# A change to a kernel

A Trainium2 kernel in raw Bass. Each change is traced through the code before it is run; then its result is given, and at the end why.

## The inputs

From the reference program:

~~~python
kernel_name = 'mk_conv_seq_d4_conv_nhwc768_r4_a6371a'
~~~

The reference program's inputs, by name, type and shape:

~~~text
x: float32 [4, 16, 16, 192]
L0_conv_norm1_g: float32 [192]
L0_conv_norm1_b: float32 [192]
L0_conv_qkv_w: float32 [192, 576]
L0_conv_qkv_b: float32 [576]
L0_conv_proj_w: float32 [192, 192]
L0_conv_proj_b: float32 [192]
L0_conv_rel_pos_h: float32 [27, 16]
L0_conv_rel_pos_w: float32 [27, 16]
L0_conv_norm2_g: float32 [192]
L0_conv_norm2_b: float32 [192]
L0_conv_mlp_w1: float32 [192, 768]
L0_conv_mlp_b1: float32 [768]
L0_conv_mlp_w2: float32 [768, 192]
L0_conv_mlp_b2: float32 [192]
L1_conv_wq: float32 [192, 576]
L1_conv_bq: float32 [576]
L1_conv_wk: float32 [192, 576]
L1_conv_bk: float32 [576]
L1_conv_wv: float32 [192, 576]
L1_conv_bv: float32 [576]
L1_conv_rel_pos_0: float32 [31, 48]
L1_conv_rel_pos_1: float32 [31, 48]
L1_conv_wo: float32 [576, 192]
L1_conv_bo: float32 [192]
L1_conv_ln1_scale: float32 [192]
L1_conv_ln1_offset: float32 [192]
L1_conv_ln2_scale: float32 [192]
L1_conv_ln2_offset: float32 [192]
L1_conv_w1: float32 [192, 768]
L1_conv_b1: float32 [768]
L1_conv_w2: float32 [768, 192]
L1_conv_b2: float32 [192]
L2_conv_g1: float32 [192]
L2_conv_beta1: float32 [192]
L2_conv_w_qkv: float32 [192, 576]
L2_conv_b_qkv: float32 [576]
L2_conv_w_proj: float32 [192, 192]
L2_conv_b_proj: float32 [192]
L2_conv_rel_pos_h: float32 [27, 16]
L2_conv_rel_pos_w: float32 [27, 16]
L2_conv_g2: float32 [192]
L2_conv_beta2: float32 [192]
L2_conv_w_fc1: float32 [192, 768]
L2_conv_b_fc1: float32 [768]
L2_conv_w_fc2: float32 [768, 192]
L2_conv_b_fc2: float32 [192]
L3_conv_w1: float32 [2, 8, 24, 24]
L3_conv_b1: float32 [2, 8, 24]
L3_conv_w2: float32 [2, 8, 24, 24]
L3_conv_b2: float32 [2, 8, 24]
~~~

## The kernel

This version passes the check below. Parts that the changes do not touch are left out, as marked.

~~~python
from contextlib import ExitStack
import numpy as np
import concourse.bass as bass
from concourse import mybir
F32 = mybir.dt.float32
F32R = mybir.dt.float32r
ALU = mybir.AluOpType
ACT = mybir.ActivationFunctionType
AX = mybir.AxisListType
NB, IMG, C = 4, 16, 192
TOK = IMG * IMG
NT = NB * TOK
TILES = NT // 128
CK = C // 2
HEADS, HALF = 12, 6
FF = 4 * C
FM = FF // 128
BIG = 2.0 ** 100
EDGE = 14
INNER = EDGE * EDGE
HALF_IN = INNER // 2
RIGHT = IMG * (IMG - EDGE)
BORDER = IMG * IMG - INNER
EDGES = 2 * BORDER
FIRST_EDGE = NB * INNER
PAD_KEYS = INNER - (IMG - EDGE) ** 2
FIRST_PAD = FIRST_EDGE + EDGES
PROBS = 2 * FIRST_EDGE + 2 * EDGES + 4 * EDGES
WINDOWS = 6
FREQ = IMG // 2 + 1
MODES = IMG * FREQ
MT = MODES // 2
NBLK, BS = 8, C // 8
SHRINK = 0.01
class Layer:
    def __init__(self, index, head_dim, window, eps, gelu):
        self.index, self.hd, self.win, self.eps, self.gelu = index, head_dim, window, eps, gelu
        self.pads = IMG % window != 0
        self.dim = HEADS * head_dim
        self.scale = head_dim ** -0.5
        self.per_chunk = CK // head_dim
        self.chunks = HEADS // self.per_chunk
        self.slot = 32 if head_dim == 16 else 64
        self.vcol = 32 if head_dim == 16 else 49
        self.per_group = 128 // self.slot
        self.groups = HEADS // self.per_group
        self.rel = 2 * window - 1
        self.npad = PAD_KEYS if self.pads else 0
        self.keys = NT + self.npad
        self.pc = self.npad // 2
        self.vtiles = 2 * NB + 2 if self.pads else TILES
        self.tiles = 1 if head_dim == 16 else 2
        self.ring = 6 if head_dim == 16 else 4
        parts = 2 if self.tiles == 1 else 1
        self.rel_row = 3 * head_dim if self.tiles == 1 else head_dim
        self.mask_row = self.rel_row + 2 * parts * window
        self.max_row = self.mask_row + (WINDOWS + 2 if self.pads else 0)
        self.rows = self.max_row + 2
        self.depth = (self.rows,) if self.tiles == 1 else (2 * head_dim + 2 * window, self.rows)
        self.aug_dmas = 3 if self.tiles == 1 else 6
        self.score_banks, self.unit_banks = ((2, 3, 4), (5,)) if self.tiles == 1 else ((2, 3), (4, 5))
        self.units = 6 if self.pads else 4
        self.pv_heads = 4 if self.pads else 2
        self.pv_steps = 5 if self.pads else 4
        self.max_units = 6 if self.pads else 4
        self.max_rows = 120 if self.pads else 128
        self.max_cols = 20 if self.pads else 16
        self.max_dmas = 2 if self.pads else 1
        self.per_pair = 4 if self.tiles == 1 else 8
LAYERS = [Layer(0, 16, 14, 1e-5, ACT.Gelu), Layer(1, 48, 16, 1e-5, ACT.Gelu_apprx_tanh),
          Layer(2, 16, 14, 1e-6, ACT.Gelu)]
def border():
    right = [(y, x, 0 if y < EDGE else 2) for y in range(IMG) for x in range(EDGE, IMG)]
    return right + [(y, x, 1) for y in range(EDGE, IMG) for x in range(EDGE)]
def key_constants(L):
    w, parts = L.win, 2 if L.tiles == 1 else 1
    n = L.keys if L.pads else TOK
    hot = np.zeros((w, parts, 2, n), np.float32)
    masks = np.zeros((WINDOWS + 2 if L.pads else 0, n), np.float32)
    ones = np.ones((2, n), np.float32)
    def place(j, kh, kw):
        hot[w - 1 - kh, :, 0, j] = 1
        hot[w - 1 - kw, :, 1, j] = 1
    if not L.pads:
        for j in range(TOK):
            place(j, *divmod(j, IMG))
        hot = hot.transpose(2, 0, 1, 3)
        return np.ascontiguousarray(np.concatenate([hot.reshape(-1, n), masks, ones]))
    for j in range(FIRST_EDGE):
        place(j, *divmod(j % INNER, w))
    for b in range(NB):
        for i, (y, x, window) in enumerate(border()):
            j = edge_keys(b // 2).start + b % 2 * BORDER + i
            place(j, y % w, x % w)
            masks[b % 2 * 3 + window, j] = 1
    j = FIRST_PAD
    real = IMG - w
    for kh in range(w):
        for kw in range(w):
            if kh < real and kw < real:
                continue
            place(j, kh, kw)
            if kw < real:
                masks[WINDOWS, j] = 1
            elif kh < real:
                masks[WINDOWS + 1, j] = 1
            j += 1
    return np.ascontiguousarray(np.concatenate([hot.reshape(-1, n), masks, ones]))
def query_masks():
    m = np.zeros((WINDOWS + 2, NT), np.float32)
    for b in range(NB):
        for i, (_, _, window) in enumerate(border()):
            j = edge_queries(b // 2).start + b % 2 * BORDER + i
            m[:WINDOWS, j] = -BIG
            m[b % 2 * 3 + window, j] = 0
            m[WINDOWS, j] = -BIG if window == 0 else 0
            m[WINDOWS + 1, j] = -BIG if window == 1 else 0
    return m
def edge_queries(k):
    return slice(FIRST_EDGE + k * EDGES, FIRST_EDGE + (k + 1) * EDGES)
def edge_keys(k):
    at = FIRST_EDGE + k * (EDGES + PAD_KEYS)
    return slice(at, at + EDGES)
def inner_keys(b, part=None):
    if part is None:
        return slice(b * INNER, (b + 1) * INNER)
    return slice(b * INNER + part * HALF_IN, b * INNER + (part + 1) * HALF_IN)
def pad_keys_of(pc):
    half = PAD_KEYS // 2
    return slice(FIRST_PAD + pc * half, FIRST_PAD + (pc + 1) * half)
def fourier():
    pos = np.arange(IMG)
    h, w, kh, kw = np.meshgrid(pos, pos, pos, np.arange(FREQ), indexing="ij")
    ang = 2 * np.pi * ((h * kh + w * kw) % IMG) / IMG
    cos, sin = np.cos(ang).reshape(TOK, MODES) / IMG, np.sin(ang).reshape(TOK, MODES) / IMG
    weight = np.tile(np.where((np.arange(FREQ) == 0) | (np.arange(FREQ) == FREQ - 1), 1.0, 2.0), IMG)
    fwd = np.concatenate([cos, -sin], 1)
    inv = np.stack([(cos * weight).T, (-sin * weight).T])
    fwd = fwd.reshape(2, 128, 2 * MODES).transpose(1, 0, 2)
    inv = inv.reshape(2, 2, MT, TOK).transpose(2, 1, 0, 3)
    return np.ascontiguousarray(fwd, np.float32), np.ascontiguousarray(inv, np.float32)
class Count:
    def __init__(self, nc, ctx, name, per_layer, step=1):
        self.sem = ctx.enter_context(nc.semaphore(name))
        self.base = [sum(per_layer[:i]) for i in range(len(per_layer) + 1)]
        self.step = step
    def at(self, layer, i):
        return self.sem, self.step * (self.base[layer] + i + 1)
SLOTS = max(L.ring for L in LAYERS)
MAX_BANK, TR_BANK, O_BANK = (0, 1), 5, (6, 7)
def alternate(main, extra):
    taken = 0
    for i, step in enumerate(main):
        yield step, False
        while taken * len(main) < (i + 1) * len(extra):
            yield extra[taken], True
            taken += 1
def spread(main, extra):
    return [step for step, _ in alternate(main, extra)] if main else extra
def chunk_units(c):
    return [(kind, c, u) for kind in ("q", "k", "rh", "rw") for u in range(2)]
def first_chunk(L, heads):
    early = [("q", 0, 0)] if L.pads else [("q", 0, 0), ("k", 0, 0)]
    out = [(*unit, 4 + k) for k, unit in enumerate(early)]
    out.append(("turn", 0, 1, 2))
    for k, unit in enumerate(u for u in chunk_units(0) if u not in early):
        out.append((*unit, k % 4))
        if L.pads and unit == ("q", 0, 1):
            out.append(("split", 0, 0, 0))
    out += [("aug", h, 0, 0) for h in range(heads)]
    return out + [("v", t, 0, 4 + 2 * (t % 2)) for t in range(L.vtiles)]
# ... lines 172 to 222 left out
def whole_attention(L):
# ... lines 224 to 237 left out
    def lay_out_heads():
        while waiting and waiting[0] < ready and waiting[0] - L.ring < scored:
            out.append(("aug", waiting.pop(0), 0, 0))
    finished = []
# ... lines 242 to 252 left out
        for k, part in enumerate(finished):
# ... lines 254 to 274 left out
    out += finished
    assert not units and not waiting
    return out
def attention_steps(L):
# ... lines 279 to 297 left out
def all_steps():
    for L in LAYERS:
        for step, i, u, bank in attention_steps(L):
            if step in ("next_ln", "next_turn"):
                yield LAYERS[L.index + 1], step[5:], i, u, bank
            else:
                yield L, step, i, u, bank
def build(nc, io, out):
    with ExitStack() as ctx:
        _build(nc, ctx, io, out)
def _build(nc, ctx, io, out):
    def sb(where, name, shape, dt=F32):
        return where.enter_context(nc.sbuf_tensor(name, shape, dt))
    def count(name, per_layer, step=1):
        return Count(nc, ctx, name, per_layer, step)
    X = sb(ctx, "X", [128, TILES, C])
    XNOS = sb(ctx, "XNOS", [128, TILES * C])
    XN = XNOS[:, :].rearrange("p (t c) -> p t c", t=TILES)
    OS = XNOS[:, 0:NT].rearrange("p (k t) -> p k t", k=2)
    XT = sb(ctx, "XT", [CK, 2, NT])
    IDN = sb(ctx, "IDN", [128, 128])
    STAT = sb(ctx, "STAT", [128, TILES, 6])
    MV = sb(ctx, "MV", [128, TILES, 2])
    STD = sb(ctx, "STD", [128, TILES])
    RSTD = sb(ctx, "RSTD", [128, TILES])
    EPS = sb(ctx, "EPS", [128, 2])
    WQKV = sb(ctx, "WQKV", [CK, 2, 3 * max(L.dim for L in LAYERS)])
    COL = [sb(ctx, f"COL{L.index}", [128, 8 + 2 * L.chunks + FM]) for L in LAYERS]
    SKB = [sb(ctx, f"SKB{L.index}", [CK, L.chunks]) for L in LAYERS]
    VB = [sb(ctx, f"VB{L.index}", [128, L.dim]) for L in LAYERS]
    B2 = [sb(ctx, f"B2_{L.index}", [128, C]) for L in LAYERS]
    RB = [sb(ctx, f"RB{L.index}", [CK, 2, L.rel, L.per_chunk]) for L in LAYERS]
    PS = ctx.enter_context(nc.psum_tensor("PS", [128, 8, 512], F32))
    mem = []
    for L in LAYERS:
# ... lines 333 to 335 left out
        m["WP"] = sb(frame, f"WP{n}", [128, L.groups, C])
        attn = ExitStack()
        rw = L.per_chunk * L.win
        m["OT"] = sb(attn, f"OT{n}", [128, L.groups, NT])
        m["REL"] = sb(attn, f"REL{n}", [rw, 2, 2, NT] if L.tiles == 1 else [2 * rw, 2, NT], F32R)
        m["QHL"] = sb(attn, f"QHL{n}", [CK, 3 if L.pads else 2, NT], F32R)
        m["KHL"] = sb(attn, f"KHL{n}", [CK, 3 if L.pads else 2, L.keys], F32R)
        m["QA"] = sb(attn, f"QA{n}", [max(L.depth), L.tiles, L.ring, NT], F32R)
        m["KA"] = sb(attn, f"KA{n}", [max(L.depth), L.tiles, L.ring, L.keys], F32R)
        if L.pads:
            m["q"] = XNOS[0:CK, 0:NT]
            m["k"] = m["OT"][0:CK, :, :].rearrange("p g t -> p (g t)")[:, 0:L.keys]
            m["PT"] = sb(attn, f"PT{n}", [EDGES, 4, PROBS])
            m["XP"] = m["PT"][0:CK, 2:4, 0:NT]
            m["KC"], m["QM"] = m["PT"][0:L.rows - L.rel_row, 0, 0:L.keys], m["PT"][0:WINDOWS + 2, 1, 0:NT]
            m["BV"] = sb(attn, f"BV{n}", [L.pc, HEADS, L.slot])
        else:
            m["q"] = sb(attn, f"QD{n}", [CK, NT])[:, :]
            m["k"] = sb(attn, f"KD{n}", [CK, NT])[:, :]
            m["PT"] = sb(attn, f"PT{n}", [128, 2, 2, NT])
            m["KC"] = sb(attn, f"KC{n}", [L.rows - L.rel_row, TOK])[:, :]
        m["NM"] = sb(attn, f"NM{n}", [L.max_rows, 2, L.max_cols // 2])
        m["HL"] = sb(attn, f"HL{n}", [L.max_rows, 2, L.max_cols], F32R)
        m["NR"] = sb(attn, f"NR{n}", [L.max_cols, 2, L.max_rows], F32R)
        m["V"] = sb(attn, f"V{n}", [128, L.vtiles, HEADS * L.vcol + L.slot - L.vcol])
        m["SUMS"] = sb(attn, f"SUMS{n}", [128, 2, L.per_group * NT // 128])
        attn.close()
        m["HT"] = sb(frame, f"HT{n}", [128, FM, NT])
        m["W1"] = sb(frame, f"W1_{n}", [CK, 2, FF])
        m["W2"] = sb(frame, f"W2_{n}", [128, FM, C])
# ... lines 366 to 368 left out
    spectral.enter_context(nc.sbuf_tensor("under_mlp", [128, 11000], F32))
    FW = sb(spectral, "FW", [128, 2, 2 * MODES])
    GI = sb(spectral, "GI", [MT, 2, 2, TOK])
    WS = sb(spectral, "WS", [CK, 2, 2, 2, CK])
# ... lines 373 to 376 left out
    XF = sb(spectral, "XF", [CK, 2, 2, NB * MODES])
    O1 = sb(spectral, "O1", [CK, 2, 2, NB * MODES])
    O2 = sb(spectral, "O2", [MT, 2, NB, 2, 2, CK])
    SH = sb(spectral, "SH", [MT, 2, 2, 2 * C])
    Y = sb(spectral, "Y", [128, TILES, C])
    spectral.close()
    def per(f):
        return [f(L) for L in LAYERS] + [0]
    dve_step = ctx.enter_context(nc.semaphore("dve_step"))
    x_in = [count(f"x_in{half}", [1, 0, 0, 0], 16) for half in range(2)]
    first_in = count("first_in", [3, 0, 0, 0], 16)
    const_in = count("const_in", [4 * 3 - 1, 0, 0, 0], 16)
    wqkv_in = count("wqkv_in", [1, 1, 1, 0], 16)
    wp_in = count("wp_in", [1, 1, 1, 0], 16)
    mlp_in = count("mlp_in", [2, 2, 2, 0], 16)
    masks_in = count("masks_in", per(lambda L: 2 if L.pads else 1), 16)
    spectral_in = count("spectral_in", [0, 0, 0, 5], 16)
    const_rows = per(lambda L: L.ring * 2)
    aug_const = count("aug_const", const_rows, 16)
    xp_done = count("xp_done", per(lambda L: 2 if L.pads else 0))
    hl_zero = count("hl_zero", [1, 1, 1, 0])
    v_ones = count("v_ones", [1, 1, 1, 0])
    pad_values = count("pad_values", per(lambda L: 1 if L.pads else 0))
    pad_keys = count("pad_keys", per(lambda L: L.chunks if L.pads else 0))
    skb_done = count("skb_done", [1, 1, 1, 0])
    mean_var = count("mean_var", [4, 4, 4, 0])
    std_done = count("std_done", [4, 4, 4, 0])
    xn_done = count("xn_done", [2 * TILES] * 3 + [0])
    xt_psum = count("xt_psum", [8, 8, 8, 0])
    xt_done = count("xt_done", [8, 8, 8, 0])
    v_psum = count("v_psum", per(lambda L: L.vtiles))
    v_done = count("v_done", per(lambda L: L.vtiles))
    two = per(lambda L: 2 * L.chunks)
    psum_of = {kind: count(kind + "_psum", two) for kind in ("q", "k", "rh", "rw")}
    q_done, k_done = count("q_done", two), count("k_done", two)
    rh_done, rw_done = count("rh_done", two), count("rw_done", two)
    rh_hi_done, rw_hi_done = count("rh_hi_done", two), count("rw_hi_done", two)
    one = per(lambda L: L.chunks)
    q_hi, q_lo, k_hi, k_lo = (count(x, one) for x in ("q_hi", "q_lo", "k_hi", "k_lo"))
    aug_in = [count(f"aug_in{r}", per(lambda L: L.aug_dmas * len(range(r, HEADS, L.ring)) * (r < L.ring)), 16)
              for r in range(SLOTS)]
    max_psum = count("max_psum", per(lambda L: HEADS * L.max_units))
    max_done = count("max_done", per(lambda L: HEADS * L.max_units))
    max_hi, max_lo = count("max_hi", [HEADS] * 3 + [0]), count("max_lo", [HEADS] * 3 + [0])
# ... lines 421 to 448 left out
    def aug_at(L, h):
        return aug_in[h % L.ring].at(L.index, (h // L.ring + 1) * L.aug_dmas - 1)
    def max_row_at(L, h):
        return max_row_in[h % 2].at(L.index, (h // 2 + 1) * L.max_dmas - 1)
    def chunk_read(L, c):
        return [aug_at(L, h) for h in range(c * L.per_chunk, (c + 1) * L.per_chunk)]
    def inverses(L, g):
        return io["inverses"][g * L.per_group:(g + 1) * L.per_group, :]
    def values(L, t, h):
        return mem[L.index]["V"][0:v_rows(L, t), t, h * L.vcol:h * L.vcol + L.slot]
    def image(ap):
        return ap.rearrange("r (b y x) -> r b y x", b=NB, y=IMG)
    def by_window(ap, b=NB):
        first = b * INNER
        edges = ap[:, first:first + b * BORDER].rearrange("r (b e) -> r b e", b=b)
        return (ap[:, 0:first].rearrange("r (b y x) -> r b y x", b=b, y=EDGE),
                edges[:, :, 0:RIGHT].rearrange("r b (y x) -> r b y x", y=IMG),
                edges[:, :, RIGHT:].rearrange("r b (y x) -> r b y x", x=EDGE))
    def by_place(ap):
        return ap[:, :, 0:EDGE, 0:EDGE], ap[:, :, :, EDGE:], ap[:, :, EDGE:, 0:EDGE]
    def rel_views(L, m, step, u, bank, low):
        axis, rows = int(step == "rw"), L.per_chunk * L.win
        if L.tiles == 2:
            p = slice(axis * rows, (axis + 1) * rows)
            tile, part = image(m["REL"][p, low, :]), slice(8 * u, 8 * u + 8)
            if step == "rh":
                return [(tile[:, :, part, :], PS[p, bank, :].rearrange("r (y b x) -> r b y x", b=NB, y=8))]
            return [(tile[:, :, :, part], PS[p, bank, :].rearrange("r (x b y) -> r b y x", b=NB, x=8))]
        inner, right, bottom = by_window(m["REL"][:, low, axis, :])
        if step == "rh":
            src = PS[0:rows, bank, :].rearrange("r (y b x) -> r b y x", b=NB, y=8)
            if u == 0:
                return [(inner[:, :, 0:8, :], src[:, :, :, 0:EDGE]), (right[:, :, 0:8, :], src[:, :, :, EDGE:])]
            return [(inner[:, :, 8:, :], src[:, :, 0:EDGE - 8, 0:EDGE]), (right[:, :, 8:, :], src[:, :, :, EDGE:]),
                    (bottom, src[:, :, EDGE - 8:, 0:EDGE])]
        src = PS[0:rows, bank, :].rearrange("r (x b y) -> r b y x", b=NB, x=8)
        if u == 0:
            return [(inner[:, :, :, 0:8], src[:, :, 0:EDGE, :]), (bottom[:, :, :, 0:8], src[:, :, EDGE:, :])]
        return [(inner[:, :, :, 8:], src[:, :, 0:EDGE, 0:EDGE - 8]), (right, src[:, :, :, EDGE - 8:]),
                (bottom[:, :, :, 8:], src[:, :, EDGE:, 0:EDGE - 8])]
    def v_rows(L, t):
        return 128 if not L.pads else HALF_IN if t < 2 * NB else EDGES
    def raw(ap):
        return ap.bitcast(F32) if ap.dtype == F32R else ap
    block = ctx.enter_context(nc.Block())
    @block.sync
    def _(sp):
        for tiles in (slice(0, TILES // 2), slice(TILES // 2, TILES)):
            sp.dma_start(X[:, tiles, :], io["x"].rearrange("(t p) c -> p t c", p=128)[:, tiles, :])\
                .then_inc(x_in[tiles.start > 0].sem, 16)
        for dst, src in ((IDN[:, :], io["idn"]), (EPS[:, :], io["eps"]), (COL[0][:, :], io["col0"])):
            sp.dma_start(dst, src).then_inc(first_in.sem, 16)
        def load_wqkv(n):
            sp.dma_start(WQKV[:, :, 0:3 * LAYERS[n].dim], io[f"wqkv{n}"]).then_inc(wqkv_in.sem, 16)
        def load_constants(L):
            n, m = L.index, mem[L.index]
            rows = L.rows - L.rel_row
            sp.dma_start(m["KC"], io[f"kc{n}"]).then_inc(masks_in.sem, 16)
            if L.pads:
                sp.dma_start(m["QM"], io["qm"]).then_inc(masks_in.sem, 16)
            sp.wait_ge(*masks_in.at(n, 1 if L.pads else 0))
            for s in range(L.ring):
                if L.pads:
                    sp.dma_start(raw(m["KA"][L.rel_row:L.rows, 0, s, :]), m["KC"]).then_inc(aug_const.sem, 16)
                    sp.dma_start(raw(m["QA"][L.mask_row:L.max_row, 0, s, :]), m["QM"]).then_inc(aug_const.sem, 16)
                else:
                    for tile, row, size in ((1, L.rel_row, rows), (0, 2 * L.hd, 2 * L.win)):
                        kdst = raw(m["KA"][row:row + size, tile, s, :])
                        sp.dma_start(kdst.rearrange("r (b t) -> r b t", b=NB),
                                     m["KC"][0:size, :].unsqueeze(1).broadcast_to([size, NB, TOK]))\
                            .then_inc(aug_const.sem, 16)
        def load_proj(n):
            sp.dma_start(mem[n]["WP"][:, :, :], io[f"wp{n}"]).then_inc(wp_in.sem, 16)
        load_wqkv(0)
        for L in LAYERS:
            n = L.index
            for dst, src in ((RB[n][:, :, :, :], io[f"rb{n}"]), (VB[n][:, :], io[f"vb{n}"].partition_broadcast(128)),
                             (B2[n][:, :], io[f"b2_{n}"].partition_broadcast(128)),
                             (COL[n][:, :], io[f"col{n}"]))[:3 if n == 0 else 4]:
                sp.dma_start(dst, src).then_inc(const_in.sem, 16)
        load_proj(0)
        load_constants(LAYERS[0])
        for L, step, h, u, bank in all_steps():
            n, m = L.index, mem[L.index]
            if step == "aug":
                s, c, i = h % L.ring, h // L.per_chunk, h % L.per_chunk
                if h >= L.ring:
                    sp.wait_ge(*scores_psum.at(n, L.units * (h - L.ring + 1) - 1))
                hd, end = L.hd, L.tiles - 1
                mine = slice(i, None, L.per_chunk)
# ... lines 539 to 544 left out
                for dst, src in moves:
                    sp.dma_start(raw(dst), raw(src)).then_inc(aug_in[s].sem, 16)
                sp.wait_ge(*k_lo.at(n, c))
                if L.pads:
# ... lines 549 to 552 left out
                for dst, src in moves:
                    sp.dma_start(raw(dst), raw(src)).then_inc(aug_in[s].sem, 16)
                sp.wait_ge(*rh_done.at(n, 2 * c + 1))
                sp.wait_ge(*rw_done.at(n, 2 * c + 1))
# ... lines 557 to 562 left out
                for dst, src in moves:
                    sp.dma_start(raw(dst), raw(src)).then_inc(aug_in[s].sem, 16)
            elif step == "maxT":
                s, p = h % L.ring, h % 2
                row = m["QA"][L.max_row:L.rows, L.tiles - 1, s, :]
# ... lines 568 to 573 left out
                for dst, src in moves:
                    sp.dma_start(raw(dst), raw(src)).then_inc(max_row_in[p].sem, 16)
            elif step == "weights":
                for wait in chunk_read(L, L.chunks - 1):
# ... lines 578 to 599 left out
            elif step == "ln" and h == 1 and u == 1:
# ... lines 601 to 606 left out
                else:
                    load_constants(LAYERS[n + 1])
            elif step == "down" and h == TILES - 1 and n + 1 < len(LAYERS):
                sp.wait_ge(*x_end.at(n, TILES - 1))
                load_proj(n + 1)
        for half in range(2):
            t = TILES // 2
            sp.wait_ge(*y_done.at(3, (half + 1) * t - 1))
            sp.dma_start(out[half * t * 128:(half + 1) * t * 128, :].rearrange("(t p) c -> p t c", p=128),
                         Y[:, half * t:(half + 1) * t, :]).then_inc(y_out.sem, 16)
        sp.wait_ge(*y_out.at(3, 1))
    @block.gpsimd
    def _(pool):
        def prepare(L):
            n, m = L.index, mem[L.index]
            if n:
                pool.wait_ge(*x_mid.at(n - 1, TILES - 1))
            nc.gpsimd.memset(m["HL"][:, :, :].bitcast(F32), 0.0).then_inc(hl_zero.sem, 1)
            v = m["V"][:, :, 0:HEADS * L.vcol].rearrange("p t (h d) -> p t h d", h=HEADS)
            for t in range(L.vtiles):
                if L.vcol > L.hd + 1:
                    nc.gpsimd.memset(v[:, t, :, L.hd + 1:], 0.0)
                if L.slot > L.vcol:
                    nc.gpsimd.memset(m["V"][:, t, HEADS * L.vcol:], 0.0)
                ins = nc.gpsimd.memset(v[:, t, :, L.hd:L.hd + 1], 1.0)
            ins.then_inc(v_ones.sem, 1)
            if L.pads:
                pool.wait_ge(*const_in.at(0, 10))
                nc.gpsimd.memset(m["BV"][:, :, L.hd + 1:], 0.0)
                nc.gpsimd.memset(m["BV"][:, :, L.hd:L.hd + 1], 1.0)
                nc.gpsimd.tensor_copy(m["BV"][:, :, 0:L.hd],
                                      VB[n][0:L.pc, :].rearrange("p (h d) -> p h d", h=HEADS))\
                    .then_inc(pad_values.sem, 1)
        prepare(LAYERS[0])
        for L, step, i, u, bank in all_steps():
            n, m = L.index, mem[L.index]
            if step in ("q", "k") and u == 1 and not (L.pads and step == "q"):
                part, done, hi_done, lo_done = (m["QHL"], q_done, q_hi, q_lo) if step == "q" else \
                    (m["KHL"], k_done, k_hi, k_lo)
                if i:
                    for wait in chunk_read(L, i - 1):
                        pool.wait_ge(*wait)
                pool.wait_ge(*done.at(n, 2 * i + 1))
                if L.pads:
                    pool.wait_ge(*pad_keys.at(n, i))
                nc.gpsimd.tensor_copy(part[:, 0, :], m[step]).then_inc(hi_done.sem, 1)
                pool.wait_ge(*hi_done.at(n, i))
                if L.pads:
                    nc.gpsimd.tensor_copy(part[:, 1, :], part[:, 0, :].bitcast(F32))
                nc.gpsimd.tensor_tensor(part[:, 2 if L.pads else 1, :], m[step], part[:, 0, :].bitcast(F32),
                                        ALU.subtract).then_inc(lo_done.sem, 1)
            elif step == "turn" and i == 0 and L.pads:
                pool.wait_ge(*xt_done.at(n, 2 * u + 1))
                for k in range(2):
                    for dst, src in zip(by_window(m["XP"][:, k, :]), by_place(image(XT[:, k, :]))):
                        ins = nc.gpsimd.tensor_copy(dst[:, 2 * u:2 * u + 2], src[:, 2 * u:2 * u + 2])
                ins.then_inc(xp_done.sem, 1)
            elif step == "divide":
                pool.wait_ge(*inv_in.at(n, i))
                for k in range(2):
                    o = m["OT"][:, i, k * 512:(k + 1) * 512]
                    nc.gpsimd.tensor_tensor(o, OS[:, k, :], o, ALU.mult).then_inc(o_done.sem, 1)
            elif step == "ln" and i == 1:
                pool.wait_ge(*xn_done.at(n, TILES + 4 * u + 3))
                for t in range(4 * u, 4 * u + 4):
                    ins = nc.gpsimd.tensor_tensor(X[:, t, :], X[:, t, :], B2[n][:, :], ALU.add)
                ins.then_inc(x_biased.sem, 1)
            elif step == "down" and i == 0 and n + 1 < len(LAYERS):
                prepare(LAYERS[n + 1])
        pool.wait_ge(*spectral_in.at(3, 4))
        nc.gpsimd.tensor_scalar(W1N[:, :, :], WS[:, 0, :, 1, :], -1.0, None, ALU.mult).then_inc(w_prep.sem, 1)
        nc.gpsimd.tensor_copy(W2S[:, :, 0, :, :], WS[:, 1, :, :, :])
        nc.gpsimd.tensor_copy(W2S[:, :, 1, 1, :], WS[:, 1, :, 0, :]).then_inc(w_prep.sem, 1)
        nc.gpsimd.tensor_scalar(W2S[:, :, 1, 0, :], WS[:, 1, :, 1, :], -1.0, None, ALU.mult).then_inc(w_prep.sem, 1)
        for u in range(8):
            pool.wait_ge(*s2_biased.at(3, u))
            if u >= 2:
                pool.wait_ge(*s2_done.at(3, u - 2))
            nc.gpsimd.tensor_scalar(SH[:, 1, u % 2, :], SH[:, 0, u % 2, :], SHRINK, -SHRINK, ALU.min, ALU.max)\
                .then_inc(s2_clamped.sem, 1)
    @block.scalar
    def _(act):
        act.wait_ge(*first_in.at(0, 2))
        for L, step, i, u, bank in all_steps():
            n, m = L.index, mem[L.index]
            if step == "ln":
                s, tiles = i, slice(4 * u, 4 * u + 4)
                e = 1 if L.eps == 1e-6 else 0
                act.wait_ge(*mean_var.at(n, 2 * s + u))
                nc.scalar.activation(STD[:, tiles], MV[:, tiles, 1], ACT.Sqrt, bias=EPS[:, e:e + 1])\
                    .then_inc(std_done.sem, 1)
            elif step == "turn":
                s = i
                g = COL[n][0:CK, 4 * s:4 * s + 4]
                for k in range(2):
                    act.wait_ge(*xt_psum.at(n, 4 * s + 2 * u + k))
                    nc.scalar.activation(XT[:, k, u * 512:(u + 1) * 512], PS[0:CK, bank + k, :], ACT.Identity,
                                         scale=g[:, k:k + 1], bias=g[:, 2 + k:3 + k]).then_inc(xt_done.sem, 1)
            elif step in ("q", "k"):
                if i and u == 0:
                    act.wait_ge(*psum_of["rw"].at(n, 2 * (i - 1) + 1))
                    act.wait_ge(*(q_lo if step == "q" else k_lo).at(n, i - 1))
                act.wait_ge(*psum_of[step].at(n, 2 * i + u))
                dst = m[step][:, u * 512:(u + 1) * 512]
                if step == "q":
                    nc.scalar.activation(dst, PS[0:CK, bank, :], ACT.Identity, bias=COL[n][0:CK, 8 + i:9 + i])\
                        .then_inc(q_done.sem, 1)
                else:
                    if i == 0 and u == 0:
                        act.wait_ge(*skb_done.at(n, 0))
                    pieces = [(dst, PS[0:CK, bank, :])]
                    if L.pads and u == 1:
# ... lines 719 to 724 left out
            elif step in ("rh", "rw"):
                act.wait_ge(*psum_of[step].at(n, 2 * i + u))
                if i and u == 0:
                    for wait in chunk_read(L, i - 1):
                        act.wait_ge(*wait)
                for dst, src in rel_views(L, m, step, u, bank, 0):
                    ins = nc.scalar.activation(dst, src, ACT.Copy)
                ins.then_inc((rh_hi_done if step == "rh" else rw_hi_done).sem, 1)
            elif step == "scores":
                h, k = i, u
                j = L.units * h + k
                bank = L.score_banks[j % len(L.score_banks)]
                if L.pads:
                    if h >= 4:
                        act.wait_ge(*pv_done.at(n, L.pv_steps * ((h - 4) // L.pv_heads) + min(k, 4)))
                    size, at, wide = ((HALF_IN, 2 * k * INNER, 2 * INNER) if k < 4 else
                                      (EDGES, 2 * FIRST_EDGE, 2 * EDGES) if k == 4 else
                                      (L.pc, 2 * FIRST_EDGE + 2 * EDGES, 4 * EDGES))
                    dst, src = m["PT"][0:size, h % 4, at:at + wide], PS[0:size, bank, 0:wide]
                else:
                    if h >= 2:
                        act.wait_ge(*pv_done.at(n, L.pv_steps * (h // 2 - 1) + 2 * (k // 2) + 1))
                    dst, src = m["PT"][:, h % 2, k % 2, (k // 2) * 512:(k // 2 + 1) * 512], PS[:, bank, :]
                act.wait_ge(*scores_psum.at(n, j))
                nc.scalar.activation(dst, src, ACT.Exp).then_inc(probs_done.sem, 1)
            elif step == "copy_o":
                act.wait_ge(*pv_done.at(n, (i + 1) * L.per_group // L.pv_heads * L.pv_steps - 1))
                if i:
                    act.wait_ge(*o_done.at(n, 2 * i - 1))
                elif L.pads:
                    act.wait_ge(*q_lo.at(n, L.chunks - 1))
                for k in range(2):
                    pieces = [(OS[:, k, :], PS[:, O_BANK[k], :])]
# ... lines 758 to 763 left out
            elif step == "gelu":
                j = FM * u + i
                act.wait_ge(*up_psum.at(n, j))
                b1 = 8 + 2 * L.chunks + i
                nc.scalar.activation(m["HT"][:, i, u * 512:(u + 1) * 512], PS[:, bank, :], L.gelu,
                                     bias=COL[n][:, b1:b1 + 1]).then_inc(gelu_done.sem, 1)
        act.wait_ge(*spectral_in.at(3, 4))
        for u in range(0, 8, 2):
            b, cc = divmod(u, 2)
            act.wait_ge(*fwd_psum.at(3, u))
            nc.scalar.activation(XF[:, cc, :, b * MODES:(b + 1) * MODES],
                                 PS[0:CK, u, 0:2 * MODES].rearrange("p (r m) -> p r m", r=2), ACT.Copy)\
                .then_inc(fwd_done.sem, 1)
        for u in range(8):
            cc, r, half = u // 4, u // 2 % 2, u % 2
            act.wait_ge(*s1_psum.at(3, u))
            nc.scalar.activation(O1[:, cc, r, half * 2 * MODES:(half + 1) * 2 * MODES], PS[0:CK, u, 0:2 * MODES],
                                 ACT.Relu, bias=SB1[:, cc, r:r + 1]).then_inc(s1_done.sem, 1)
    @block.vector
    def _(dve):
        steps = [0]
        def link(ins):
            steps[0] += 1
            ins.then_inc(dve_step, 1)
            dve.wait_ge(dve_step, steps[0])
        dve.wait_ge(*first_in.at(0, 2))
        for L, step, i, u, bank in all_steps():
# ... lines 791 to 862 left out
            elif step == "max":
# ... lines 864 to 871 left out
                else:
                    dst, src = nm[0:EDGES, 4 + u:5 + u], PS[0:EDGES, bank, 0:EDGES + PAD_KEYS]
                nc.vector.tensor_reduce(dst, src, AX.X, ALU.max, negate=True).then_inc(max_done.sem, 1)
                if u == L.max_units - 1:
                    if h == 0:
                        dve.wait_ge(*hl_zero.at(n, 0))
                    elif h >= 2:
                        dve.wait_ge(*maxT_psum.at(n, h - 2))
# ... lines 880 to 917 left out
        def shrink(u):
            b, mt = divmod(u, 2)
            dve.wait_ge(*s2_clamped.at(3, u))
            view = "p (c r k) -> p r c k"
            nc.vector.tensor_tensor(O2[:, mt, b, :, :, :], SH[:, 0, u % 2, :].rearrange(view, c=2, r=2),
                                    SH[:, 1, u % 2, :].rearrange(view, c=2, r=2), ALU.subtract)\
                .then_inc(s2_done.sem, 1)
# ... lines 925 to 938 left out
    def _(pe):
        free_by = {}
        def claim(bank, event):
            if bank in free_by:
                pe.wait_ge(*free_by[bank])
            free_by[bank] = event
        def mm(dst, lhsT, rhs, start, stop, loose=False):
            return nc.tensor.matmul(dst, lhsT, rhs, start=start, stop=stop, skip_group_check=loose)
        pe.wait_ge(*first_in.at(0, 2))
        for L, step, i, u, bank in all_steps():
# ... lines 949 to 956 left out
                                                   XN[:, 4 * u + t, k * CK:(k + 1) * CK], IDN[:, :])
                    last.then_inc(xt_psum.sem, 1)
            elif step == "v":
                t, rows = i, v_rows(L, i)
                pe.wait_ge(*(xp_done.at(n, 1) if L.pads else xt_done.at(n, 2 * (t // 4) + 1)))
                wide = min(D, 288)
                for g in range(D // wide):
                    claim(bank + g, v_done.at(n, t))
                    for k in range(2):
                        if not L.pads:
                            tokens = XT[:, k, t * 128:(t + 1) * 128]
                        elif t < 2 * NB:
                            tokens = m["XP"][:, k, t * HALF_IN:(t + 1) * HALF_IN]
                        else:
                            tokens = m["XP"][:, k, edge_queries(t - 2 * NB)]
                        last = mm(PS[0:rows, bank + g, 0:wide], tokens,
                                  WQKV[:, k, 2 * D + g * wide:2 * D + (g + 1) * wide], k == 0, k == 1)
                last.then_inc(v_psum.sem, 1)
            elif step in ("q", "k"):
                c, part = i, int(step == "k")
                pe.wait_ge(*wqkv_in.at(n, 0))
                permuted = part and L.pads
                pe.wait_ge(*(xp_done.at(n, 1) if permuted else xt_done.at(n, 2 * u + 1)))
                tokens = m["XP"] if permuted else XT
                claim(bank, (k_done if part else q_done).at(n, 2 * c + u))
                for k in range(2):
                    last = mm(PS[0:CK, bank, :], WQKV[:, k, part * D + c * CK:part * D + (c + 1) * CK],
                              tokens[:, k, u * 512:(u + 1) * 512], k == 0, k == 1)
                last.then_inc(psum_of[step].sem, 1)
            elif step in ("rh", "rw"):
# ... lines 987 to 994 left out
                for y in range(8):
                    at = 8 * u + y
                    last = mm(PS[row0:row0 + rows, bank, y * 64:(y + 1) * 64],
                              RB[n][:, axis, at % L.win:at % L.win + L.win, :],
                              qd[:, :, :, at] if axis else qd[:, :, at, :], True, True)
                last.then_inc(psum_of[step].sem, 1)
            elif step == "max":
                h, s, j = i, i % L.ring, L.max_units * i + u
                bank = MAX_BANK[j % 2]
                if u == 0:
                    pe.wait_ge(*aug_at(L, h))
                    pe.wait_ge(*aug_const.at(n, const_rows[n] - 1))
                claim(bank, max_done.at(n, j))
                if not L.pads:
                    for a in range(2):
                        k = 2 * u + a
                        for tile in range(2):
                            deep = L.depth[0] if tile == 0 else L.max_row
                            last = mm(PS[:, bank, a * TOK:(a + 1) * TOK],
                                      m["QA"][0:deep, tile, s, k * 128:(k + 1) * 128],
                                      m["KA"][0:deep, tile, s, u * TOK:(u + 1) * TOK], tile == 0, tile == 1)
                elif u < NB:
                    for part in range(2):
                        last = mm(PS[0:HALF_IN, bank, part * INNER:(part + 1) * INNER],
                                  m["QA"][0:L.mask_row, 0, s, inner_keys(u, part)],
                                  m["KA"][0:L.mask_row, 0, s, inner_keys(u)], True, True)
                else:
                    at = FIRST_EDGE if u == NB else FIRST_PAD
                    last = mm(PS[0:EDGES, bank, 0:EDGES + PAD_KEYS], m["QA"][0:L.max_row, 0, s, edge_queries(u - NB)],
                              m["KA"][0:L.max_row, 0, s, at:at + EDGES + PAD_KEYS], True, True)
                last.then_inc(max_psum.sem, 1)
            elif step == "maxT":
                h = i
                pe.wait_ge(*max_lo.at(n, h))
                claim(TR_BANK, maxT_done.at(n, h))
                nc.tensor.transpose(PS[0:L.max_cols, TR_BANK, 0:L.max_rows], m["HL"][:, h % 2, :].bitcast(F32),
                                    IDN[0:L.max_rows, 0:L.max_rows]).then_inc(maxT_psum.sem, 1)
            elif step == "scores":
                h, k, s = i, u, i % L.ring
                if k == 0:
                    pe.wait_ge(*max_row_at(L, h))
                j = L.units * h + k
                bank = L.score_banks[j % len(L.score_banks)]
                claim(bank, probs_done.at(n, j))
                if not L.pads:
                    for b in (2 * (k // 2), 2 * (k // 2) + 1):
                        k0 = b * TOK + (k % 2) * 128
                        for tile, deep in enumerate(L.depth):
                            last = mm(PS[:, bank, (b % 2) * TOK:(b % 2 + 1) * TOK],
                                      m["KA"][0:deep, tile, s, k0:k0 + 128],
                                      m["QA"][0:deep, tile, s, b * TOK:(b + 1) * TOK],
# ... lines 1046 to 1062 left out
            elif step == "pv":
# ... lines 1064 to 1069 left out
                o = {(h, k): PS[h % L.per_group * L.slot:(h % L.per_group + 1) * L.slot, O_BANK[k], :]
                     for h in pair for k in range(2)}
                if not L.pads:
                    b = u
                    pe.wait_ge(*probs_done.at(n, L.units * pair[-1] + 2 * (u // 2) + 1))
                    for kc in range(2):
                        for h in pair:
                            last = mm(o[h, b // 2][:, (b % 2) * TOK:(b % 2 + 1) * TOK], values(L, 2 * b + kc, h),
                                      m["PT"][:, h % 2, kc, b * TOK:(b + 1) * TOK],
                                      b % 2 == 0 and kc == 0, kc == 1, True)
                elif u < NB:
                    b = u
                    pe.wait_ge(*probs_done.at(n, L.units * pair[-1] + u))
                    for kc in range(2):
                        at = (2 * b + kc) * INNER
                        for h in pair:
                            last = mm(o[h, b // 2][:, (b % 2) * INNER:(b % 2 + 1) * INNER], values(L, 2 * b + kc, h),
                                      m["PT"][0:HALF_IN, h % 4, at:at + INNER],
                                      b % 2 == 0 and kc == 0, kc == 1, True)
                else:
                    pe.wait_ge(*probs_done.at(n, L.units * pair[-1] + L.units - 1))
                    if i == 0:
                        pe.wait_ge(*pad_values.at(n, 0))
                    for e in range(2):
                        at = 2 * FIRST_EDGE + e * EDGES
                        for h in pair:
                            mm(o[h, e][:, 2 * INNER:], values(L, 2 * NB + e, h),
                               m["PT"][0:EDGES, h % 4, at:at + EDGES], False, False, True)
                        for pc in range(2):
                            at = 2 * FIRST_EDGE + 2 * EDGES + (2 * pc + e) * EDGES
                            for h in pair:
                                last = mm(o[h, e][:, 2 * INNER:], m["BV"][:, h, :],
                                          m["PT"][0:L.pc, h % 4, at:at + EDGES], False, pc == 1, True)
                last.then_inc(pv_done.sem, 1)
            elif step == "proj":
# ... lines 1105 to 1146 left out
        for u in range(8):
# ... lines 1148 to 1150 left out
            mm(PS[0:CK, u, 0:2 * MODES], own, XF[:, cc, r, cols], True, False)
            mm(PS[0:CK, u, 0:2 * MODES], other, XF[:, cc, 1 - r, cols], False, True).then_inc(s1_psum.sem, 1)
        pe.wait_ge(*s1_done.at(3, 7))
        for u in range(8):
# ... lines 1155 to 1170 left out
def _pack(inputs):
    def f(name):
        return np.asarray(inputs[name])
    def cols(v, parts):
        return v.reshape(-1, parts).T
    def rows(w, parts):
        return w.reshape(-1, parts, w.shape[-1]).transpose(1, 0, 2)
# ... lines 1178 to 1182 left out
    for L, (prefix, keys) in zip(LAYERS, names):
# ... lines 1184 to 1194 left out
        at = 0
# ... lines 1196 to 1212 left out
    arrays["eps"] = np.tile(np.array([1e-5, 1e-6], np.float32), (128, 1))
    arrays["fwd"], arrays["inv"] = fourier()
    per = CK // BS
# ... lines 1216 to 1224 left out
def kernel(**inputs):
    import concourse.bacc as _bacc
    from concourse.bass_utils import run_bass_kernel_spmd as _run
    nc = _bacc.Bacc("TRN2", target_bir_lowering=False, num_devices=1)
    arrays = _pack(inputs)
    io = {k: nc.dram_tensor(f"in_{k}", v.shape, F32, kind="ExternalInput").ap() for k, v in arrays.items()}
    io["inverses"] = nc.dram_tensor("inverses", (HEADS, NT), F32).ap()
    out = nc.dram_tensor("out_y", (NT, C), F32, kind="ExternalOutput").ap()
    build(nc, io, out)
    r = _run(nc, [{f"in_{k}": v for k, v in arrays.items()}], core_ids=[0])
    return r.results[0]["out_y"].reshape(NB, IMG, IMG, C)
~~~

## The check

Each version is built for the chip and then run in the instruction-level simulator with its race detector on. The run must end, and the outputs must be finite and agree with the reference within bounds. A version can fail by a data race, a semaphore race, a deadlock, NaN or inf, wrong values, a read of memory that it has not written, or a refusal by the build. The simulator fills memory that was never written with NaN and refuses most reads of bytes that still belong to an earlier tile. The race detector takes semaphore waits and drains, with what follows from them, as order. Queue order serves between TensorE's matmuls and transposes, except in the row-tile case below; on another engine it does not order a compute instruction's write after an earlier compute instruction's read, whatever the distance. It also counts as data races, when nothing orders them, two engines on one PSUM bank and 32-partition quadrant, reads included; two matmuls from different row tiles of one tiling mode into one bank and quadrant; and two Pool instructions in which different Q7 cores both read or both write the same 16 partitions, the cores being counted from each operand's start partition. A wait on an engine's compute instruction covers its earlier compute instructions. Most reads of SBUF or PSUM bytes last written under another tensor's name are refused, padding included.

## Change 1, to the kernel above

~~~diff
--- before.py
+++ after.py
@@ -54,9 +54,9 @@
         parts = 2 if self.tiles == 1 else 1
         self.rel_row = 3 * head_dim if self.tiles == 1 else head_dim
         self.mask_row = self.rel_row + 2 * parts * window
-        self.max_row = self.mask_row + (WINDOWS + 2 if self.pads else 0)
-        self.rows = self.max_row + 2
-        self.depth = (self.rows,) if self.tiles == 1 else (2 * head_dim + 2 * window, self.rows)
+        self.max_row = 126
+        self.rows = 128
+        self.depth = (self.rows,) * self.tiles
         self.aug_dmas = 3 if self.tiles == 1 else 6
         self.score_banks, self.unit_banks = ((2, 3, 4), (5,)) if self.tiles == 1 else ((2, 3), (4, 5))
         self.units = 6 if self.pads else 4
@@ -76,7 +76,7 @@
     w, parts = L.win, 2 if L.tiles == 1 else 1
     n = L.keys if L.pads else TOK
     hot = np.zeros((w, parts, 2, n), np.float32)
-    masks = np.zeros((WINDOWS + 2 if L.pads else 0, n), np.float32)
+    masks = np.zeros((L.max_row - L.mask_row, n), np.float32)
     ones = np.ones((2, n), np.float32)
     def place(j, kh, kw):
         hot[w - 1 - kh, :, 0, j] = 1
@@ -107,7 +107,7 @@
             j += 1
     return np.ascontiguousarray(np.concatenate([hot.reshape(-1, n), masks, ones]))
 def query_masks():
-    m = np.zeros((WINDOWS + 2, NT), np.float32)
+    m = np.zeros((LAYERS[0].max_row - LAYERS[0].mask_row, NT), np.float32)
     for b in range(NB):
         for i, (_, _, window) in enumerate(border()):
             j = edge_queries(b // 2).start + b % 2 * BORDER + i
@@ -345,9 +345,9 @@
         if L.pads:
             m["q"] = XNOS[0:CK, 0:NT]
             m["k"] = m["OT"][0:CK, :, :].rearrange("p g t -> p (g t)")[:, 0:L.keys]
-            m["PT"] = sb(attn, f"PT{n}", [EDGES, 4, PROBS])
+            m["PT"] = sb(attn, f"PT{n}", [128, 4, PROBS])
             m["XP"] = m["PT"][0:CK, 2:4, 0:NT]
-            m["KC"], m["QM"] = m["PT"][0:L.rows - L.rel_row, 0, 0:L.keys], m["PT"][0:WINDOWS + 2, 1, 0:NT]
+            m["KC"], m["QM"] = m["PT"][0:L.rows - L.rel_row, 0, 0:L.keys], m["PT"][0:L.max_row - L.mask_row, 1, 0:NT]
             m["BV"] = sb(attn, f"BV{n}", [L.pc, HEADS, L.slot])
         else:
             m["q"] = sb(attn, f"QD{n}", [CK, NT])[:, :]
@@ -391,10 +391,11 @@
     mlp_in = count("mlp_in", [2, 2, 2, 0], 16)
     masks_in = count("masks_in", per(lambda L: 2 if L.pads else 1), 16)
     spectral_in = count("spectral_in", [0, 0, 0, 5], 16)
-    const_rows = per(lambda L: L.ring * 2)
+    const_rows = per(lambda L: L.ring * (2 if L.pads else 3))
     aug_const = count("aug_const", const_rows, 16)
     xp_done = count("xp_done", per(lambda L: 2 if L.pads else 0))
     hl_zero = count("hl_zero", [1, 1, 1, 0])
+    pt_zero = count("pt_zero", per(lambda L: 1 if L.pads else 0))
     v_ones = count("v_ones", [1, 1, 1, 0])
     pad_values = count("pad_values", per(lambda L: 1 if L.pads else 0))
     pad_keys = count("pad_keys", per(lambda L: L.chunks if L.pads else 0))
@@ -487,7 +488,7 @@
         return [(inner[:, :, :, 8:], src[:, :, 0:EDGE, 0:EDGE - 8]), (right, src[:, :, :, EDGE - 8:]),
                 (bottom[:, :, :, 8:], src[:, :, EDGE:, 0:EDGE - 8])]
     def v_rows(L, t):
-        return 128 if not L.pads else HALF_IN if t < 2 * NB else EDGES
+        return EDGES if L.pads and t >= 2 * NB else 128
     def raw(ap):
         return ap.bitcast(F32) if ap.dtype == F32R else ap
     block = ctx.enter_context(nc.Block())
@@ -517,6 +518,10 @@
                         sp.dma_start(kdst.rearrange("r (b t) -> r b t", b=NB),
                                      m["KC"][0:size, :].unsqueeze(1).broadcast_to([size, NB, TOK]))\
                             .then_inc(aug_const.sem, 16)
+                    zeros = m["KC"][2 * L.win:rows - 2, :]
+                    sp.dma_start(raw(m["QA"][L.mask_row:L.max_row, 1, s, :]).rearrange("r (b t) -> r b t", b=NB),
+                                 zeros.unsqueeze(1).broadcast_to([L.max_row - L.mask_row, NB, TOK]))\
+                        .then_inc(aug_const.sem, 16)
         def load_proj(n):
             sp.dma_start(mem[n]["WP"][:, :, :], io[f"wp{n}"]).then_inc(wp_in.sem, 16)
         load_wqkv(0)
@@ -622,6 +627,10 @@
             if n:
                 pool.wait_ge(*x_mid.at(n - 1, TILES - 1))
             nc.gpsimd.memset(m["HL"][:, :, :].bitcast(F32), 0.0).then_inc(hl_zero.sem, 1)
+            if L.pads:
+                pool.wait_ge(*hl_zero.at(n, 0))
+                nc.gpsimd.memset(m["PT"][96:128, :, 0:2 * FIRST_EDGE], 0.0).then_inc(pt_zero.sem, 1)
+                pool.wait_ge(*pt_zero.at(n, 0))
             v = m["V"][:, :, 0:HEADS * L.vcol].rearrange("p t (h d) -> p t h d", h=HEADS)
             for t in range(L.vtiles):
                 if L.vcol > L.hd + 1:
@@ -735,6 +744,8 @@
                 j = L.units * h + k
                 bank = L.score_banks[j % len(L.score_banks)]
                 if L.pads:
+                    if h == 0 and k == 0:
+                        act.wait_ge(*pt_zero.at(n, 0))
                     if h >= 4:
                         act.wait_ge(*pv_done.at(n, L.pv_steps * ((h - 4) // L.pv_heads) + min(k, 4)))
                     size, at, wide = ((HALF_IN, 2 * k * INNER, 2 * INNER) if k < 4 else
@@ -966,7 +977,7 @@
                         if not L.pads:
                             tokens = XT[:, k, t * 128:(t + 1) * 128]
                         elif t < 2 * NB:
-                            tokens = m["XP"][:, k, t * HALF_IN:(t + 1) * HALF_IN]
+                            tokens = m["XP"][:, k, t * HALF_IN:t * HALF_IN + 128]
                         else:
                             tokens = m["XP"][:, k, edge_queries(t - 2 * NB)]
                         last = mm(PS[0:rows, bank + g, 0:wide], tokens,
@@ -1016,8 +1027,8 @@
                 elif u < NB:
                     for part in range(2):
                         last = mm(PS[0:HALF_IN, bank, part * INNER:(part + 1) * INNER],
-                                  m["QA"][0:L.mask_row, 0, s, inner_keys(u, part)],
-                                  m["KA"][0:L.mask_row, 0, s, inner_keys(u)], True, True)
+                                  m["QA"][0:L.max_row, 0, s, inner_keys(u, part)],
+                                  m["KA"][0:L.max_row, 0, s, inner_keys(u)], True, True)
                 else:
                     at = FIRST_EDGE if u == NB else FIRST_PAD
                     last = mm(PS[0:EDGES, bank, 0:EDGES + PAD_KEYS], m["QA"][0:L.max_row, 0, s, edge_queries(u - NB)],
@@ -1084,7 +1095,7 @@
                         at = (2 * b + kc) * INNER
                         for h in pair:
                             last = mm(o[h, b // 2][:, (b % 2) * INNER:(b % 2 + 1) * INNER], values(L, 2 * b + kc, h),
-                                      m["PT"][0:HALF_IN, h % 4, at:at + INNER],
+                                      m["PT"][:, h % 4, at:at + INNER],
                                       b % 2 == 0 and kc == 0, kc == 1, True)
                 else:
                     pe.wait_ge(*probs_done.at(n, L.units * pair[-1] + L.units - 1))
~~~

### Trace

1. The hunks.
- `Layer`: `max_row = 126`, `rows = 128`, `depth = (128,) * tiles`. Touches the shapes of QA, KA, KC and the depth of the max and scores matmuls.
- `key_constants`, `query_masks`: mask arrays get `max_row - mask_row` rows.
- PT of padded layers gets 128 partitions; QM widens.
- `const_rows`: 3 per slot for layer 1. New semaphore `pt_zero`.
- `v_rows`: 128 for inner tiles.
- `load_constants`: new DMA of zero rows into QA tile 1, on `aug_const`.
- `prepare`: Pool memset of `PT[96:128, :, 0:2 * FIRST_EDGE]`.
- Scalar `scores`: first Exp waits on `pt_zero`.
- PE `v`: 128 tokens per inner tile.
- PE `max`: inner depth `0:L.max_row`.
- PE `pv`: inner matmuls read all 128 partitions of PT.

2. Numbers. Layers 0 and 2: hd 16, win 14, tiles 1, parts 2, pads. rel_row 48, mask_row 48 + 56 = 104, old max_row 112, old rows 114. New: mask rows 104:126, 22 rows; KC has 128 - 48 = 80 rows = 56 + 22 + 2, matching the concatenation. Layer 1: hd 48, win 16, tiles 2, no pads. rel_row 48, mask_row 48 + 32 = 80, old max_row 80, old depth (96 + 32, 82) = (128, 82). New depth (128, 128); KC has 32 + 46 + 2 = 80 rows. INNER 196, HALF_IN 98, EDGES 120, FIRST_EDGE 784. Bytes per partition are unchanged for every tensor, since only partition counts grow.

3. Does a deeper matmul in padded layers meet unwritten rows? `KA[L.rel_row:L.rows, 0, s, :]` is filled from KC, rows 48:128. `QA[L.mask_row:L.max_row, 0, s, :]` is filled from QM, rows 104:126. Rows 112:126 are zero on both sides. For inner keys and inner queries the rows 104:112 are zero too, because both functions write masks only at border and pad positions. The inner max at depth 126 therefore adds 0 × 0. Rows 126:128 of QA come from `row = m["QA"][L.max_row:L.rows, L.tiles - 1, s, :]` and meet the two rows of ones. All constant rows are covered by `pe.wait_ge(*aug_const.at(n, const_rows[n] - 1))`.

4. Layer 1 constants. Per slot: tile 1 of KA rows 48:128 from `KC[0:80]`, tile 0 rows 96:128 from `KC[0:32]`, and the new copy of `KC[32:78]` into QA tile 1 rows 80:126. That is 46 rows on each side, all from the zero mask block. The statement sits inside the slot loop's else branch, so 4 slots give 12 increments. `const_rows` = [12, 12, 12, 0]; layer 1 waits for 16 × 24 = 384, layer 2 for 16 × 36 = 576, each the full count issued up to that layer. The source is ordered by `sp.wait_ge(*masks_in.at(n, 0))`. The destination names each element once; a repeating source is allowed according to the Trainium skill, "DMA: Bandwidth & Descriptors". The rows the aug DMAs write are left out.

5. Who else writes the bytes of the new memset? It covers partitions 96:128, slots 0..3, columns 0:1568. KC is `PT[0:80, 0, ...]`, QM is `PT[0:22, 1, ...]`, XP is `PT[0:96, 2:4, ...]`. All end at or below partition 95, so the SP loads and the XP copies do not overlap it. The inner Exp writes `PT[0:98, h % 4, at:at + 392]` with at = 0, 392, 784, 1176, overlapping partitions 96 and 97. `pt_zero.base` = [0, 1, 1, 2, 2], so Scalar waits for 1 in layer 0 and 2 in layer 2 at h = 0, k = 0; every later Exp is issued behind that wait. In layer 2 the memset follows `pool.wait_ge(*x_mid.at(n - 1, TILES - 1))`, which orders it after layer 1's attention tensors are finished. Whether layer 1's frame holds HT, W1 or W2 on those addresses is set by left-out lines; attention tensors close before those are allocated, and `load_constants(LAYERS[n + 1])` writes PT at the same stage.

6. Do Pool cores collide? Counted from start partition 96, the memset puts core 0 on partitions 96:112 and core 1 on 112:128. The preceding HL memset (120 partitions from 0) has cores 6 and 7 there, and so do the V memsets after it. The Trainium skill, "GPSIMD Engine Reference", states that consecutive Pool instructions are no barrier between cores. Before: `pool.wait_ge(*hl_zero.at(n, 0))`, which covers the HL memset and all earlier Pool work. After: `pool.wait_ge(*pt_zero.at(n, 0))` precedes the V memsets. Both sides are closed. A 32-partition range starting at 96 is one whole quadrant of SBUF, which Pool may write.

7. The `v` step. For t = 0 the tokens are 0:128, for t = 3 294:422, for t = 7 686:814, inside NT = 1024. XP columns 784 onward are the edge part, written by the same copies, and the wait is `xp_done.at(n, 1)`, the last increment. The stationary operand has 128 columns and the output is `PS[0:128, bank + g, 0:192]` in the claimed bank. Edge tiles keep 120 rows.

8. Are V rows 98:128 written before `values()` reads them? `values` now returns `V[0:128, t, h * 32:h * 32 + 32]`. Columns 16 and 17:32 are memset on all 128 partitions by `prepare`. Columns 0:16 come from the PSUM evacuation counted by `v_done`, which is in left-out Vector lines. The printed code gives `v_rows` as the single helper for this row count, used by `values` and by PE, and VB is broadcast to 128 partitions, so a 128-row bias operand exists. No printed line leaves these rows short.

9. The inner `pv` matmul. lhsT has 128 rows, and rhs `PT[:, h % 4, at:at + INNER]` has 128 rows, with at = (2b + kc) × 196 from 0 to 1372, ending at 1568, exactly the zeroed width. Partitions 0:98 are written by Exp, 98:128 stay zero, since no later writer reaches them in columns below 1568: the k = 4 and k = 5 Exps start at columns 1568 and 1808. Rows 98:128 of V are finite values of neighbouring tokens, multiplied by zero, so outputs and the ones-column sums are unchanged. Order of the read after the memset: `pt_zero`, then Exp, then `pe.wait_ge(*probs_done.at(n, L.units * pair[-1] + u))`. The bytes are written under the name `PT{n}`. The start flags are untouched. Edge matmuls still read `PT[0:EDGES]` and `PT[0:L.pc]`, both written by Exp.

10. Layer 1 max and scores. Tile 1 depth becomes 126 for max and 128 for scores; rows 80:126 are zero in KA and QA, behind the `aug_const` wait of step 4. No PSUM bank or claim changes.

11. Weighing. No printed line shows a race, a miscount or an unwritten read. The riskiest new access is the Pool memset from partition 96, closed by the `hl_zero` and `pt_zero` waits on Pool and the `pt_zero` wait on Scalar. Residual risk lies in the left-out V evacuation and aug moves. The version is expected to pass.

Verdict before the run: it passes the check (chance of passing: 77 in 100).

### Result

The version passed the check. It also gave the right result on a Trainium2 chip.

## Why change 1 passed

A near version failed with a data race:

~~~text
RaceCondition: Serialization hazard (Pool instruction with Q7 core 6 writing SBUF partitions 96-111 then Pool instruction with Q7 core 0 writing SBUF partitions 96-111): the earlier instruction is Pool instruction #5 and engine Pool is only synchronized with Pool instructions through #4 when the current instruction issues; two Q7 cores both reading, or both writing, the same 16 SBUF partitions at the same time can corrupt data and hang the Pool engine (seen on trn2 hardware). Make the Pool engine wait for the earlier instruction's completion before it issues the current one.
Earlier instruction:
[cut]
~~~

From that version to this one:

~~~diff
--- before.py
+++ after.py
@@ -629,5 +629,7 @@
             nc.gpsimd.memset(m["HL"][:, :, :].bitcast(F32), 0.0).then_inc(hl_zero.sem, 1)
             if L.pads:
+                pool.wait_ge(*hl_zero.at(n, 0))
                 nc.gpsimd.memset(m["PT"][96:128, :, 0:2 * FIRST_EDGE], 0.0).then_inc(pt_zero.sem, 1)
+                pool.wait_ge(*pt_zero.at(n, 0))
             v = m["V"][:, :, 0:HEADS * L.vcol].rearrange("p t (h d) -> p t h d", h=HEADS)
             for t in range(L.vtiles):
~~~

The change holds because the new Pool memset is fenced from its Pool neighbours. `nc.gpsimd.memset(m["PT"][96:128, :, 0:2 * FIRST_EDGE], 0.0)` starts at partition 96, so by the check's count from each operand's start partition, core 0 writes 96-111. The HL memset before it covers 120 partitions from 0, which puts core 6 on 96-111. The near version had no wait between the two, and its message names core 6 then core 0 on 96-111; the HL memset followed by the PT memset is the likely pair, as the instruction text is cut. `pool.wait_ge(*hl_zero.at(n, 0))` closes it. `pool.wait_ge(*pt_zero.at(n, 0))` does the same for the V memsets, which bring core 6 back; dropping only that wait is not run.

The deciding rule is the message's: two Q7 cores must not write the same 16 partitions unordered, whatever the tensors. On trn2 this has been seen to corrupt data and hang the engine, as the message says; the near version was not run on a chip. The Trainium skill, "GPSIMD Engine Reference", says consecutive Pool instructions are no barrier between cores. In the kernel before the change, the memsets in `prepare` all started at partition 0, so each partition group kept one core and needed no wait.

The trace in hindsight. Step 6 decided it: it counted cores from partition 96, found cores 6 and 7 in the HL and V memsets, and quoted both Pool waits. Steps 4 and 10 rested on left-out aug moves, step 5 on left-out frame allocation, and step 8 on the left-out V evacuation, inferred from `v_rows`. The pass settles these: V rows 98:128 were written before `values()` read them, and the deeper QA and KA rows were covered. The chip run also gave the right result.

To carry over. When a change adds a Pool instruction whose operand starts at a partition other than its Pool neighbours' start, count the Q7 cores from each start partition. Check for a Pool wait both before and after it, even where the tensors differ.
